# A change to a kernel

A Trainium2 kernel in raw Bass. Each change is traced through the code before it is run; then its result is given, and at the end why.

## The inputs

From the reference program:

~~~python
kernel_name = 'mk_vit_tower_d1_tok_img1024_r4_ce68cd'
~~~

The reference program's inputs, by name, type and shape:

~~~text
x: float32 [16, 256, 64, 2]
L0_tok_log_dt: float32 [256]
L0_tok_inv_A_real: float32 [256, 64]
L0_tok_A_imag: float32 [256, 64]
L0_tok_B_ri: float32 [256, 64, 2]
L0_attn_norm1_g: float32 [256]
L0_attn_norm1_b: float32 [256]
L0_attn_qkv_w: float32 [768, 256]
L0_attn_proj_w: float32 [256, 256]
L0_attn_proj_b: float32 [256]
L0_attn_norm2_g: float32 [256]
L0_attn_norm2_b: float32 [256]
L0_attn_fc1_w: float32 [1024, 256]
L0_attn_fc1_b: float32 [1024]
L0_attn_fc2_w: float32 [256, 1024]
L0_attn_fc2_b: float32 [256]
L0_ffn_Wq: float32 [256, 256]
L0_ffn_routers: float32 [255, 256]
L0_ffn_leaf_keys: float32 [256, 256]
L0_ffn_leaf_values: float32 [256, 256]
L0_ffn_Wout_w: float32 [256, 256]
L0_ffn_Wout_b: float32 [256]
~~~

## The kernel

This version passes the check below. Parts that the changes do not touch are left out, as marked.

~~~python
from contextlib import ExitStack
import concourse.bass as bass
from concourse import mybir
ALU = mybir.AluOpType
ACT = mybir.ActivationFunctionType
F32 = mybir.dt.float32
F32R = mybir.dt.float32r
P = 128
B, H, N, L = 16, 256, 64, 256
D = L
KD = D // P
HALVES = H // P
EPS = 1e-5
# ... lines 14 to 28 left out
TT = 4
GT = TT * P
GROUPS = B * H // GT
LAST = GROUPS - 1
HT = 256
# ... lines 34 to 38 left out
LEVELS = 8
LEAVES = 256
# ... lines 41 to 47 left out
CREDIT = 64
def vit_tower(nc, logdt, inv_ar, a_im, b_ri, c_ri, n1g, n1b, qkvT, projT, proj_b, n2g, n2b, fc1T, fc1_b,
              fc2T, fc2_b, wq, routersT, leafT, woutT, wout_b, consts, out):
    with ExitStack() as ctx:
# ... lines 52 to 100 left out
        leafh, leafl = (sb(f"leaf{x}", [P, KD, D], F32R) for x in "hl")
# ... lines 102 to 161 left out
        x2 = sb("x2", [P, TT, D])
# ... lines 163 to 169 left out
        h1 = sb("h1", [P, TT, D])
        x4 = sb("x4", [P, TT, D])
        o1 = sb("o1", [P, TT, D])
        x4Th, x4Tl = (sb(f"x4T{x}", [P, KD, GT], F32R) for x in "hl")
        th = sb("th", [P, TT, LEAVES])
        lpA = sb("lpA", [P, TT, LEAVES // 2])
        lpB = sb("lpB", [P, TT, LEAVES])
        lTh, lTl = (sb(f"lT{x}", [P, KD, GT], F32R) for x in "hl")
        outb = sb("outb", [P, TT, D])
        bst4 = sb("bst4", [P, TT, 6])
        mv4 = sb("mv4", [P, TT, 2])
        pst4 = sb("pst4", [P, 4, TT])
        assert max(cursor[0], phase1_end) <= nc.sbuf_usable_end, (cursor[0], phase1_end)
        PS = ps("PS", [P, 8, 512])
        def bank(b, w=512):
# ... lines 185 to 218 left out
        x4T, x4Thd, x4Tld, gtmm = (lsem(x) for x in ("x4T", "x4Thd", "x4Tld", "gtmm"))
        thdone, tree, lT, lThd, lTld = (lsem(x) for x in ("thdone", "tree", "lT", "lThd", "lTld"))
        lvmm, outdone, outst = (lsem(x) for x in ("lvmm", "outdone", "outst"))
        lf1, lga, lgl, lf2 = (lsem(x) for x in ("lf1", "lga", "lgl", "lf2"))
        zh1, zv4, zx4, zo1 = ([lsem(f"{x}{h}") for h in range(HALVES)] for x in ("zh1", "zv4", "zx4", "zo1"))
        zxT, zxh, zxl, zgt = ([lsem(f"{x}{h}") for h in range(HALVES)] for x in ("zxT", "zxh", "zxl", "zgt"))
        zth, ztr, zlT, zlh = ([lsem(f"{x}{h}") for h in range(HALVES)] for x in ("zth", "ztr", "zlT", "zlh"))
        zll, zlv, zout = ([lsem(f"{x}{h}") for h in range(HALVES)] for x in ("zll", "zlv", "zout"))
        block = ctx.enter_context(nc.Block())
        def last_bank(s):
            return PS[:, (0, 1, 4, 5)[s % 4], 0:HT]
        def last_slot(x, s):
            return x[:, s % 4 // 2, s % 2 * HT:(s % 2 + 1) * HT]
        def last_tiles(h):
            return slice(2 * h, 2 * h + 2)
        def last_x(x, h):
# ... lines 235 to 240 stand in the diff
            return (1, 6)[i]
        def sums_bank(c):
            return 7 if c % 2 and c not in (5, 7) else 0
        def sums_before(c):
            return max([x for x in range(c) if sums_bank(x) == sums_bank(c)], default=-1)
# ... lines 246 to 253 left out
        def three(pe, dst, ah, al, bh, bl, start, stop, **kw):
            pe.matmul(dst, ah, bh, start=start, stop=False, **kw)
            pe.matmul(dst, al, bh, start=False, stop=False, **kw)
            return pe.matmul(dst, ah, bl, start=False, stop=stop, **kw)
        @block.sync
        def _(sp):
            halves = [slice(r * N, (r + 1) * N) for r in range(2)]
            sp.dma_start(ldt[:, :], logdt.unsqueeze(0).to_broadcast([P, H])).then_inc(ld_exp, 16)
            for rows in halves:
                sp.dma_start(iar[rows, :], inv_ar).then_inc(ld_exp, 16)
            for r, rows in enumerate(halves):
                sp.dma_start(btab[rows, 0, :], b_ri[r]).then_inc(ld_b, 16)
                sp.dma_start(btab[rows, 1, :], b_ri[1 - r]).then_inc(ld_b, 16)
            sp.dma_start(const[:, :], consts).then_inc(ld_const, 16)
            for n, v in enumerate((n1g, n1b, n2g, n2b)):
                sp.dma_start(nrm[:, n, :], v).then_inc(ld_const, 16)
            sp.dma_start(fc1bias[:, :], fc1_b).then_inc(ld_const, 16)
            sp.dma_start(qkvraw[:, :, :], qkvT.rearrange("(k p) o -> p k o", p=P)).then_inc(ld_qkv, 16)
            for s in sems:
                sp.sem_inc(s, CREDIT)
            def load_c(it, par):
                n = 2 * it + par
                sp.wait_ge(c0done, CREDIT + n - 1)
                sp.wait_ge(wdone, CREDIT + 2 * n - 3)
                sp.dma_start(craw[:, par, 0, :, :], c_ri[:, :, bass.ds(n * CH, CH), :].rearrange(
                    "r n h c -> (r n) h c")).then_inc(cld[par], 16)
                sp.wait_ge(wdone, CREDIT + 2 * (n - 1))
                for r in range(2):
                    sp.dma_start(craw[r * N:(r + 1) * N, par, 1, :, :],
                                 c_ri[1 - r, :, bass.ds(n * CH, CH), :]).then_inc(crossld[par], 16)
            def load_h0(s):
                half, g = s // GROUPS, s % GROUPS
                sp.dma_start(h0[:, half, 2 * g:2 * g + 2, :],
                             h0s[half * P:(half + 1) * P, 2 * g:2 * g + 2].rearrange(
                                 "h c d a -> h c (d a)")).then_inc(h0ld[s], 16)
            def store_h0(n):
                sp.wait_ge(tokout, CREDIT + n + 1)
                sp.dma_start(h0s[n * CH:(n + 1) * CH].rearrange("(g f) c d a -> (f c d) g a", f=2),
                             tokev[:, n % 2, :, :]).then_inc(h0st[n % 2], 16)
            def store_q(s):
                sp.wait_ge(qdone, CREDIT + s + 1)
                x = slice(s // GROUPS * HT, (s // GROUPS + 1) * HT)
                sp.dma_start(qs[:, :, s % GROUPS, x].rearrange("k p x -> p k x"), qe[:, s % 2, :, :]).then_inc(qst[s % 2], 16)
            def load_weight(dst, src):
                sp.dma_start(dst, src.rearrange("(k p) o -> p k o", p=P)).then_inc(ld_w2, 16)
            for par in range(2):
                load_c(0, par)
            sp.wait_ge(pool_set, 1)
# ... lines 302 to 307 left out
            for par in range(2):
                sp.wait_ge(h0st[par], CREDIT + 16 * (PAIRS // 2))
# ... lines 310 to 321 left out
            for par in range(2):
                sp.wait_ge(h0st[par], CREDIT + 16 * PAIRS)
# ... lines 324 to 330 left out
            sp.wait_ge(dve_set, DVE_W1)
            sp.wait_ge(act_set, 4)
            for dst, src in ((pbias, proj_b), (fc2bias, fc2_b), (woutbias, wout_b)):
                sp.dma_start(dst[:, :], src.unsqueeze(0).to_broadcast([P, D])).then_inc(ld_bias, 16)
            def load_q(g):
                sp.wait_ge(attmm, CREDIT + g)
                for k in range(KD):
                    sp.dma_start(qf[:, k, :, :].rearrange("p t x -> p (t x)"),
                                 qs[k, :, bass.ds(g, 1), :].rearrange("p o x -> p (o x)")).then_inc(qfd, 16)
            def store_out(g):
                sp.wait_ge(outdone, CREDIT + 2 * (g + 1))
                for half in range(HALVES):
                    sp.dma_start(out[bass.ds(2 * g, 2), half * P:(half + 1) * P, :].rearrange("c p d -> p c d"),
                                 outb[:, 2 * half:2 * half + 2, :]).then_inc(outst, 16)
            for k in range(2):
                sp.wait_ge(qst[k], CREDIT + 16 * (GROUPS // 2 + 1))
# ... lines 347 to 353 left out
            for k in range(2):
                sp.wait_ge(qst[k], CREDIT + 16 * GROUPS)
            load_q(2)
            with sp.Fori(2, GROUPS - 1) as g:
                load_q(g + 1)
                store_out(g - 2)
# ... lines 360 to 369 stand in the diff
            def link(ins):
                count[0] += 1
                ins.then_inc(pool_set, 1)
                pool.wait_ge(pool_set, count[0])
            link(pool.memset(routraw[:, :, LEAVES - 1:LEAVES], 0.0))
            def rotated(outr, outi, ar, ai, br, bi, t):
                link(pool.tensor_tensor(outr, ar, br, ALU.mult))
                link(pool.tensor_tensor(t, ai, bi, ALU.mult))
                link(pool.tensor_tensor(outr, outr, t, ALU.subtract))
                link(pool.tensor_tensor(outi, ar, bi, ALU.mult))
                link(pool.tensor_tensor(t, ai, br, ALU.mult))
                link(pool.tensor_tensor(outi, outi, t, ALU.add))
# ... lines 382 to 386 left out
            def shifted(half):
                hs = slice(half * P, (half + 1) * P)
# ... lines 389 to 392 left out
            def rotate(it, par):
                n = 2 * it + par
                pool.wait_ge(tokmm, CREDIT + n - 1)
                for x, w in enumerate((Wa, Wb)):
# ... lines 397 to 403 left out
                    pool.tensor_tensor(w[:, par, :, :, 1:ND].rearrange("p h c d -> p d h c"), c, u,
                                       ALU.mult).then_inc(wdone, 1)
            def scales(s):
# ... lines 407 to 409 left out
                pool.tensor_scalar(pst[:, 0, :], v, EPS, None, ALU.add).then_inc(r1done, 1)
                pool.tensor_scalar(pst[:, 1, :], v, 1.0 + EPS, EPS * EPS, ALU.mult, ALU.add).then_inc(r1done, 1)
# ... lines 412 to 434 left out
            def rows(bias):
                return bias[:, :].unsqueeze(1).to_broadcast([P, TT, D])
            def add_proj_bias(g):
                pool.wait_ge(x1done, CREDIT + 4 * (g + 1))
                pool.tensor_tensor(x1[:, :, :], x1[:, :, :], rows(pbias), ALU.add).then_inc(x1b, 1)
            def rstd(g, stats, per, mv, pst, used, uses, done):
# ... lines 441 to 443 left out
                pool.tensor_scalar(pst[:, 0, :], mv[:, :, 1], EPS, None, ALU.add).then_inc(done, 1)
                pool.wait_ge(done, CREDIT + 3 * g + 1)
                pool.tensor_tensor(pst[:, 1, :], pst[:, 0, :], halfpow[:, 0, :], ALU.pow).then_inc(done, 1)
                pool.wait_ge(done, CREDIT + 3 * g + 2)
                pool.tensor_tensor(pst[:, 3, :], pst[:, 2, :], pst[:, 1, :], ALU.mult).then_inc(done, 1)
            def residual(g):
# ... lines 450 to 452 left out
                x = x2[:, :, :].rearrange("p (h c) d -> p h (c d)", h=HALVES)
                r_ = r.rearrange("p (h c) d -> p h (c d)", h=HALVES)
                apart(pool)
                pool.tensor_tensor(r_, h, x, ALU.add).then_inc(r2done, 1)
                pool.wait_ge(r2done, CREDIT + 2 * g + 1)
                apart(pool)
                pool.tensor_tensor(r, r, rows(fc2bias), ALU.add).then_inc(r2done, 1)
            def out_bias(g):
                pool.wait_ge(h1done, CREDIT + 11 * (g + 1))
                pool.wait_ge(outdone, CREDIT + 2 * g)
                pool.tensor_tensor(o1[:, :, :], h1[:, :, :], rows(woutbias), ALU.add).then_inc(o1done, 1)
            def turn(it, a, m):
# ... lines 465 to 470 left out
                if m:
                    rstd(it - 1, h1done, 11, mv4, pst4, x4done, 4, v4done)
# ... lines 473 to 475 left out
                pool.wait_ge(qst[k], CREDIT + 16 * GROUPS)
            turn(1, True, True)
            with pool.Fori(2, GROUPS) as it:
                turn(it, True, True)
# ... lines 480 to 492 stand in the diff
                pool.wait_ge(outdone, CREDIT + 2 * LAST)
                pool.tensor_tensor(o1[:, x, :], h1[:, x, :], woutbias[:, :].unsqueeze(1).to_broadcast([P, 2, D]),
                                   ALU.add).then_inc(zo1[h], 1)
            last_rstd(0)
# ... lines 497 to 500 left out
        def _(act):
# ... lines 502 to 512 left out
            act.activation(X[:, :, 0], btab[:, 0, :], ACT.Copy, scale=sgn[:, 1:2]).then_inc(b_out, 1)
            act.activation(Y[:, :, 0], btab[:, 1, :], ACT.Copy, scale=-2.0).then_inc(b_out, 1)
            act.wait_ge(dve_set, DVE_Z)
            act.activation(PS[:, 0, 0:H], pw[:, 0, 0, :], ACT.Square).then_inc(act_tab, 1)
            act.activation(m, pw[:, 0, 1, :], ACT.Square).then_inc(act_tab, 1)
            act.wait_ge(dve_set, DVE_Z + 3)
            for j in range(1, LOGS - 1):
# ... lines 520 to 523 left out
                act.activation(PS[:, 0, 0:H], power(j)[0], ACT.Square).then_inc(act_tab, 1)
# ... lines 525 to 531 left out
            for d in range(ND - 1):
                if d == 2:
                    act.wait_ge(dve_set, DVE_POWERS + 6)
                act.activation(U[:, 1, d, :], ui[:, d, :], ACT.Copy, scale=sgn[:, 0:1]).then_inc(u_out, 1)
# ... lines 536 to 580 left out
            def y_high(s):
                act.wait_ge(yT, CREDIT + s + 1)
                act.wait_ge(kvmm, CREDIT + 2 * (s - 1))
                for k in range(KD):
                    y = PS[:, 4, k * HT:(k + 1) * HT]
                    act.activation(y, y, ACT.Identity, bias=nrm[:, 1, k:k + 1], scale=nrm[:, 0, k:k + 1]).then_inc(
# ... lines 587 to 595 left out
            def kv_parts(s, i):
# ... lines 597 to 600 left out
                act.activation(ke[:, i, :], PS[:, b, 0:D], ACT.Exp).then_inc(kvact, 1)
                act.activation(kr[:, i, :], PS[:, b, 0:D], ACT.Relu).then_inc(kvact, 1)
# ... lines 603 to 607 left out
                act.activation(v, PS[:, b, D:2 * D].rearrange("p (k c) -> p k c", k=KD), ACT.Copy).then_inc(kvact, 1)
# ... lines 609 to 625 left out
            act.activation(b1add[:, :], PS[:, 0, 0:JH], ACT.Copy).then_inc(b1copied, 1)
# ... lines 627 to 663 left out
            act.activation(leafh[:, :, :], leafraw[:, :, :], ACT.Copy, scale=2.0 ** -LEVELS).then_inc(act_set, 1)
            for s in range(CHUNKS - FIRST + 2, SPREAD):
                step(s)
            def high(dst, b, made, g, used, uses, done):
                act.wait_ge(made, CREDIT + g + 1)
                act.wait_ge(used, CREDIT + uses)
                for k in range(KD):
                    act.activation(dst(k), bank(b + k), ACT.Copy).then_inc(done, 1)
            def gelu(g, j):
                n = JH * g + j
                act.wait_ge(f1mm, CREDIT + n + 1)
                act.activation(bank(j % 2), bank(j % 2), ACT.Gelu, bias=fc1bias[:, j:j + 1]).then_inc(gact, 1)
# ... lines 676 to 678 left out
            def remake_x1(g):
                act.wait_ge(x2done, CREDIT + 11 * g)
                for t in range(TT):
                    m, r = (mr[:, x, t // 2, bass.ds(2 * g + t % 2, 1)] for x in range(2))
                    h = h0[:, t // 2, bass.ds(2 * g + t % 2, 1), :].rearrange("p o d -> p (o d)")
                    act.activation(x1[:, t, :], h, ACT.Identity, bias=m, scale=r).then_inc(x1done, 1)
            def normalize(dst, x, pst, g, scale, used, uses, done):
                act.wait_ge(scale, CREDIT + 3 * (g + 1))
                act.wait_ge(used, CREDIT + uses)
                for t in range(TT):
                    act.activation(dst[:, t, :], x[:, t, :], ACT.Identity, bias=pst[:, 3, t:t + 1],
                                   scale=pst[:, 1, t:t + 1]).then_inc(done, 1)
            def turn(it, a, m, f):
# ... lines 692 to 708 left out
                if f:
                    act.wait_ge(gtmm, CREDIT + it - 1)
                    act.wait_ge(tree, CREDIT + 16 * (it - 2))
                    for b in range(2):
                        act.activation(th[:, 2 * b:2 * b + 2, :], bank(6 + b), ACT.Tanh, scale=0.5).then_inc(
# ... lines 714 to 722 left out
                if f:
                    high(lambda k: lTh[:, k, :], 6, lT, it - 2, lvmm, it - 2, lThd)
# ... lines 725 to 730 left out
            act.activation(fc1h[:, 0, :], fc1raw[:, 0, :], ACT.Copy, scale=nrm[:, 2, 0:1]).then_inc(act_set, 1)
            step(SPREAD + 2)
            act.activation(fc1h[:, 1, :], fc1raw[:, 1, :], ACT.Copy, scale=nrm[:, 2, 1:2]).then_inc(act_set, 1)
            act.activation(fc2h[:, :, :], fc2raw[:, :, :], ACT.Copy).then_inc(act_set, 1)
            step(SPREAD + 3)
            normalize(xh2, x2, pst2, 0, v2done, attT, 1, xh2done)
# ... lines 737 to 745 left out
            def last_gelu(s):
                j = s % JH
                act.wait_ge(lf1, CREDIT + s + 1)
                act.activation(last_bank(s), last_bank(s), ACT.Gelu, bias=fc1bias[:, j:j + 1]).then_inc(lga, 1)
# ... lines 750 to 755 left out
            def normalize_tiles(first):
                act.wait_ge(v4done, CREDIT + 3 * LAST)
                act.wait_ge(x4T, CREDIT + LAST - 1)
                for t in (first, first + 1):
                    act.activation(x4[:, t, :], h1[:, t, :], ACT.Identity, bias=pst4[:, 3, t:t + 1],
                                   scale=pst4[:, 1, t:t + 1]).then_inc(x4done, 1)
            def tanh():
                act.wait_ge(gtmm, CREDIT + LAST)
# ... lines 764 to 783 stand in the diff
                act.activation(last_x(lTh, h), last_out(h), ACT.Copy).then_inc(zlh[h], 1)
            last_gelu(0)
            last_gelu(1)
            last_gelu(2)
            normalize_tiles(0)
# ... lines 789 to 791 left out
            high(lambda k: x4Th[:, k, :], 6, x4T, LAST - 1, gtmm, LAST - 1, x4Thd)
            last_gelu(5)
            last_gelu(6)
            last_gelu(7)
            tanh()
            last_gelu(8)
# ... lines 798 to 804 stand in the diff
            last_gelu(14)
# ... lines 806 to 815 stand in the diff
            count = [0]
            def link(ins):
                count[0] += 1
                ins.then_inc(dve_set, 1)
                dve.wait_ge(dve_set, count[0])
# ... lines 821 to 832 left out
            link(dve.scalar_tensor_tensor(zr, ea, -0.5, dt, ALU.mult, ALU.mult))
            dve.wait_ge(ld_aim, 16 * 2)
            link(dve.scalar_tensor_tensor(zi, aim[:, :], 0.5, dt, ALU.mult, ALU.mult))
            link(dve.tensor_scalar(omz, zr, -1.0, 1.0, ALU.mult, ALU.add))
            link(dve.scalar_tensor_tensor(nr, zr, 1.0, omz, ALU.add, ALU.mult))
            dve.wait_ge(act_tab, 4)
            tt(den, den, t0, ALU.add)
            tt(nr, nr, t0, ALU.subtract)
            link(dve.reciprocal(t1, den))
            tt(pw[:, 0, 0, :], nr, t1, ALU.mult)
            link(dve.scalar_tensor_tensor(pw[:, 0, 1, :], zi, 2.0, t1, ALU.mult, ALU.mult))
            assert count[0] == DVE_Z, count[0]
            link(dve.scalar_tensor_tensor(pw[:, 1, 1, :], pw[:, 0, 0, :], 2.0, pw[:, 0, 1, :], ALU.mult, ALU.mult))
            dve.wait_ge(act_tab, 6)
            tt(pw[:, 1, 0, :], PS[:, 0, 0:H], base[:, 9, :], ALU.subtract)
            tt(base[:, 10, :], PS[:, 0, 0:H], base[:, 9, :], ALU.add)
            for j in range(1, LOGS - 1):
                (wr, wi), (dr, di) = power(j), power(j + 1)
                link(dve.scalar_tensor_tensor(di, wr, 2.0, wi, ALU.mult, ALU.mult))
                dve.wait_ge(act_tab, 6 + 2 * j)
                link(dve.scalar_tensor_tensor(dr, PS[:, 0, 0:H], 2.0, base[:, 10 - j % 2, :], ALU.mult, ALU.subtract))
            assert count[0] == DVE_POWERS, count[0]
            t = PS[:, 2, 0:H]
            for to, op, first, second in ((U[:, 0, 2, :], ALU.subtract, 0, 1), (ui[:, 2, :], ALU.add, 1, 0)):
                (ar, ai), (br, bi) = power(6), power(7)
                tt(t, ai, (br, bi)[second], ALU.mult)
                tt(to, ar, (br, bi)[first], ALU.mult)
# ... lines 860 to 874 left out
            def products(n, b):
# ... lines 876 to 880 left out
                for r, (e, to) in enumerate(((Er, Ma), (Ei, Mb[:, :, :, :]))):
                    x = xy[:, :, r, :].unsqueeze(3).to_broadcast([P, CH, NA, EX])
                    w = e[:, bass.ds(n * CH, CH), :].unsqueeze(2).to_broadcast([P, CH, NA, EX])
                    dve.tensor_tensor(to, x, w, ALU.mult).then_inc(vdone, 1)
            def product_sums(n, par):
# ... lines 886 to 889 left out
                dve.tensor_tensor(M[:, par, :, :, 1:NE], Ma, Mb[:, :, :, :], ALU.add).then_inc(vdone, 1)
# ... lines 891 to 908 left out
            def norm1_apply(s):
# ... lines 910 to 912 left out
                for i in range(2):
                    dve.tensor_scalar(xh[:, s % 2 * 2 + i, :], tile(s, i), mv1[:, s, i, 0:1],
                                      pst1[:, s, 3, i:i + 1], ALU.subtract, ALU.mult).then_inc(xh1, 1)
                m, r = (mr[:, x, s // GROUPS, image(s, 0):image(s, 0) + 2] for x in range(2))
                r1 = pst1[:, s, 2, :]
                dve.scalar_tensor_tensor(m, mv1[:, s, :, 0], -1.0, r1, ALU.mult, ALU.mult).then_inc(xh1, 1)
                dve.tensor_copy(r, r1).then_inc(xh1, 1)
            def y_low(s):
                dve.wait_ge(kvmm, CREDIT + 2 * (s - 1))
                dve.wait_ge(yhd, CREDIT + s + 1)
                dve.tensor_tensor(yl[:, s % 2, :, :].rearrange("p k x -> p (k x)"), bank(4),
                                  yh[:, s % 2, :, :].rearrange("p k x -> p (k x)").bitcast(F32),
                                  ALU.subtract).then_inc(yld, 1)
            def q_elu(s):
                dve.wait_ge(qact, CREDIT + 2 * (s + 1))
                q = qe[:, s % 2, :, :]
                dve.scalar_tensor_tensor(q, q, 1.0, qr[:, :, :], ALU.min, ALU.add).then_inc(qdone, 1)
            def k_elu(s, i):
# ... lines 931 to 938 left out
                dve.scalar_tensor_tensor(k, e, 1.0, r, ALU.min, ALU.add).then_inc(kdone, 1)
            def kv_mask(c):
# ... lines 941 to 943 left out
                dve.tensor_tensor(m[:, :, 0:P], new[:, :, 0:P], mask.unsqueeze(1).to_broadcast([P, KD, P]),
                                  ALU.mult).then_inc(kvdone, 1)
                dve.tensor_tensor(m[:, :, P:QW], new[:, :, P:P + 1].to_broadcast([P, KD, HPB]),
                                  mask8.unsqueeze(1).to_broadcast([P, KD, HPB]), ALU.mult).then_inc(kvdone, 1)
# ... lines 948 to 1043 left out
            def residual2(g, bank0=4):
# ... lines 1045 to 1048 left out
                for b in range(2):
                    dve.tensor_tensor(x2[:, 2 * b:2 * b + 2, :], PS[:, bank0 + b, :].rearrange("p (t d) -> p t d", t=2),
                                      x1[:, 2 * b:2 * b + 2, :], ALU.add).then_inc(x2done, 1)
                stats(x2, bst2, mv2, pst2, x2done, CREDIT + 11 * g + 2)
            def gelu_low(g, j):
# ... lines 1054 to 1056 left out
                dve.tensor_tensor(gl[:, j % 2, :], bank(j % 2), gh[:, j % 2, :].bitcast(F32),
                                  ALU.subtract).then_inc(gldone, 1)
            def leaf_probabilities(g, first, last):
                k = CREDIT + 16 * g
                if first == 0:
                    dve.wait_ge(tree, k)
                    dve.wait_ge(thdone, CREDIT + 2 * (g + 1))
                    dve.wait_ge(lT, CREDIT + g)
                    dve.tensor_scalar(lpA[:, :, 1:2], th[:, :, 0:1], 1.0, None, ALU.add).then_inc(tree, 1)
                    dve.tensor_scalar(lpA[:, :, 0:1], th[:, :, 0:1], -1.0, 1.0, ALU.mult, ALU.add).then_inc(
                        tree, 1)
                for level in range(max(first, 1), last):
# ... lines 1069 to 1072 left out
                    dve.wait_ge(tree, k + 2 * level)
                    dve.scalar_tensor_tensor(pairs[:, :, :, 1], th[:, :, n - 1:2 * n - 1], 1.0, nodes,
                                             ALU.add, ALU.mult).then_inc(tree, 1)
                    dve.wait_ge(tree, k + 2 * level + 1)
                    dve.scalar_tensor_tensor(pairs[:, :, :, 0], nodes, 2.0, pairs[:, :, :, 1],
                                             ALU.mult, ALU.subtract).then_inc(tree, 1)
            def finish(g):
                dve.wait_ge(lvmm, CREDIT + g + 1)
                dve.wait_ge(o1done, CREDIT + g + 1)
                dve.wait_ge(outst, CREDIT + 32 * g)
                for b in range(2):
                    dve.tensor_tensor(outb[:, 2 * b:2 * b + 2, :],
                                      PS[:, 6 + b, :].rearrange("p (t d) -> p t d", t=2),
                                      o1[:, 2 * b:2 * b + 2, :], ALU.add).then_inc(outdone, 1)
            def after_mlp(g, more):
# ... lines 1088 to 1092 left out
                for b in range(2):
                    dve.tensor_tensor(h1[:, 2 * b:2 * b + 2, :], PS[:, 2 + b, :].rearrange("p (t d) -> p t d", t=2),
                                      r[:, 2 * b:2 * b + 2, :], ALU.add).then_inc(h1done, 1)
# ... lines 1096 to 1142 left out
            link(dve.scalar_tensor_tensor(fc1l[:, 0, :], fc1raw[:, 0, :], nrm[:, 2, 0:1], fc1h[:, 0, :].bitcast(F32),
                                          ALU.mult, ALU.subtract))
# ... lines 1145 to 1147 left out
            link(dve.scalar_tensor_tensor(fc1l[:, 1, :], fc1raw[:, 1, :], nrm[:, 2, 1:2], fc1h[:, 1, :].bitcast(F32),
                                          ALU.mult, ALU.subtract))
            step(SPREAD + 3)
            for j in range(2):
                w = slice(j * JH // 2, (j + 1) * JH // 2)
                tt(fc2l[:, w, :], fc2raw[:, w, :], fc2h[:, w, :].bitcast(F32), ALU.subtract)
# ... lines 1154 to 1167 left out
            def last_gelu_low(s):
# ... lines 1169 to 1173 left out
                dve.tensor_tensor(last_slot(gl, s), last_bank(s), last_slot(gh, s).bitcast(F32),
                                  ALU.subtract).then_inc(lgl, 1)
            def last_h1(h):
                x = last_tiles(h)
# ... lines 1178 to 1181 left out
                dve.tensor_tensor(h1[:, x, :], last_out(h), r2[:, LAST % 2, x, :], ALU.add).then_inc(zh1[h], 1)
                dve.wait_ge(zh1[h], CREDIT + 1)
                for t in (2 * h, 2 * h + 1):
                    dve.bn_stats(bst4[:, t, :], h1[:, t, :]).then_inc(zh1[h], 1)
                dve.wait_ge(zh1[h], CREDIT + 3)
# ... lines 1187 to 1206 stand in the diff
                    nodes = src[:, x, 0:n]
                    dve.wait_ge(done, CREDIT + 2 * level)
                    dve.scalar_tensor_tensor(pairs[:, :, :, 1], th[:, x, n - 1:2 * n - 1], 1.0, nodes,
                                             ALU.add, ALU.mult).then_inc(done, 1)
                    dve.wait_ge(done, CREDIT + 2 * level + 1)
                    dve.scalar_tensor_tensor(pairs[:, :, :, 0], nodes, 2.0, pairs[:, :, :, 1],
                                             ALU.mult, ALU.subtract).then_inc(done, 1)
            def last_leaf_low(h):
                dve.wait_ge(zlh[h], CREDIT + 1)
                dve.wait_ge(lvmm, CREDIT + LAST)
# ... lines 1217 to 1227 stand in the diff
            for s in range(5, 8):
                last_gelu_low(s)
            leaf_probabilities(LAST - 1, 0, 4)
            last_gelu_low(8)
            last_gelu_low(9)
# ... lines 1233 to 1236 left out
            leaf_probabilities(LAST - 1, 6, LEVELS)
            last_gelu_low(12)
            last_gelu_low(13)
            last_x4_low(0)
            last_gelu_low(14)
# ... lines 1242 to 1254 stand in the diff
            def tokens(n, par, b):
                pe.wait_ge(wdone, CREDIT + 2 * (n + 1))
                pe.wait_ge(c0done, CREDIT + n + 1)
                pe.wait_ge(m0done, CREDIT + n + 1)
                pe.wait_ge(vdone, CREDIT + 3 * (n + 1))
                for i in range(CH):
                    rows = slice(64 * (i % 2), 64 * (i % 2) + 64)
                    dst = PS[rows, b, (i // 2) * SH:(i // 2 + 1) * SH]
                    for x, w in enumerate((Wa, Wb)):
                        mm = pe.matmul(dst, w[:, par, i, :, :].rearrange("p c d -> p (c d)"),
                                       M[:, par, i, :, :].rearrange("p a e -> p (a e)"), start=x == 0, stop=x == 1)
                mm.then_inc(tokmm, 1)
            def transposes(src, b, done):
                for k in range(KD):
                    for t in range(TT):
                        mm = pe.transpose(PS[:, b + k, t * P:(t + 1) * P], src[:, t, k * P:(k + 1) * P], ident)
                mm.then_inc(done, 1)
            def y_transposes(s):
                pe.wait_ge(xh1, CREDIT + 4 * s + 2)
                pe.wait_ge(yld, CREDIT + s)
                for k in range(KD):
                    for i in range(2):
                        mm = pe.transpose(PS[:, 4, k * HT + i * P:k * HT + (i + 1) * P],
                                          xh[:, s % 2 * 2 + i, k * P:(k + 1) * P], ident)
                mm.then_inc(yT, 1)
            def q_products(s):
# ... lines 1281 to 1283 left out
                for o in range(KD):
                    w = slice(o * P, (o + 1) * P)
                    for k in range(KD):
                        mm = three(pe, PS[:, 5, o * HT:(o + 1) * HT], qkvh[:, k, w], qkvl[:, k, w], yh[:, s % 2, k, :],
                                   yl[:, s % 2, k, :], k == 0, k == KD - 1)
                mm.then_inc(qmm, 1)
            def kv_products(s, i):
                x = slice(i * P, (i + 1) * P)
                pe.wait_ge(kvact, CREDIT + 3 * (2 * s + i - 1))
                for k in range(KD):
                    mm = three(pe, bank(kv_bank(i)), yh[:, s % 2, k, x], yl[:, s % 2, k, x], qkvh[:, k, D:3 * D],
                               qkvl[:, k, D:3 * D], k == 0, k == KD - 1)
                mm.then_inc(kvmm, 1)
            def kv_sums(c):
# ... lines 1298 to 1301 left out
                for half in range(HALVES):
                    for k in range(KD):
                        key = (kvm[:, c, k, 0:P], kt[:, i, k * P:(k + 1) * P])[half]
                        value = (vt0[:, c, k, :], vt[:, i, k, :])[half]
                        mm = pe.matmul(PS[:, sums_bank(c), k * (P + 1):(k + 1) * (P + 1)], key, value,
                                       start=half == 0 and k == 0, stop=half == 1, skip_group_check=True)
                mm.then_inc(ksmm, 1)
# ... lines 1309 to 1312 left out
            for o in range(KD):
                for k in range(KD):
                    mm = pe.matmul(PS[:, 4, o * LEAVES:(o + 1) * LEAVES], wqraw[:, k, o * P:(o + 1) * P],
                                   routraw[:, k, :], start=k == 0, stop=k == KD - 1)
            mm.then_inc(pe_set, 1)
            for o in range(KD):
                for k in range(KD):
                    mm = pe.matmul(PS[:, 5, o * D:(o + 1) * D], leafraw[:, k, o * P:(o + 1) * P], woutraw[:, k, :],
                                   start=k == 0, stop=k == KD - 1)
            mm.then_inc(pe_set, 1)
            for j in range(JH):
                for k in range(KD):
                    mm = pe.matmul(PS[:, 0, j:j + 1], fc1raw[:, k, j * P:(j + 1) * P], nrm[:, 3, k:k + 1],
                                   start=k == 0, stop=k == KD - 1)
            mm.then_inc(pe_set, 1)
# ... lines 1328 to 1360 left out
            def attention(g, banks=(4, 5, 6)):
                pe.wait_ge(qfd, CREDIT + 32 * (g + 1))
                pe.wait_ge(x2Tld, CREDIT + KD * g)
                pe.wait_ge(outdone, CREDIT + 2 * (g - 2))
                for t in range(TT):
                    for k in range(KD):
                        r = t * KD + k
                        kv = kvm[:, bass.ds(2 * g + t % 2, 1), k, :].rearrange("p o x -> p (o x)")
# ... lines 1369 to 1381 stand in the diff
                    pe.wait_ge(x2Tld, CREDIT + KD * (g + 1))
                    pe.wait_ge(x2Thd, CREDIT + KD * (g + 1))
                pe.wait_ge(gldone, CREDIT + n - 1)
                w = slice(j * P, (j + 1) * P)
                buf = bass.ds(g % 2, 1)
                for k in range(KD):
                    xh_, xl_ = (x[:, buf, k, :].rearrange("p o t -> p (o t)") for x in (x2Th, x2Tl))
                    mm = three(pe, bank(j % 2), fc1h[:, k, w], fc1l[:, k, w], xh_, xl_, k == 0, k == KD - 1)
                mm.then_inc(f1mm, 1)
            def fc2(g, j):
# ... lines 1392 to 1396 left out
                for t in range(TT):
                    x = slice(t * P, (t + 1) * P)
                    mm = three(pe, PS[:, 2 + t // 2, (t % 2) * D:(t % 2 + 1) * D], gh[:, j % 2, x],
                               gl[:, j % 2, x], fc2h[:, j, :], fc2l[:, j, :], j == 0 and t % 2 == 0,
                               j == JH - 1, skip_group_check=True)
                mm.then_inc(f2mm, 1)
            def turn(it, a, m, f):
# ... lines 1404 to 1418 left out
                if f:
                    pe.wait_ge(x4done, CREDIT + 4 * (it - 1))
                    pe.wait_ge(outdone, CREDIT + 2 * (it - 2))
                    transposes(x4, 6, x4T)
# ... lines 1423 to 1486 left out
            def last_fc1(s):
# ... lines 1488 to 1497 left out
                for k in range(KD):
                    mm = three(pe, last_bank(s), fc1h[:, k, w], fc1l[:, k, w], x2Th[:, LAST % 2, k, x],
                               x2Tl[:, LAST % 2, k, x], k == 0, k == KD - 1)
                mm.then_inc(lf1, 1)
            def last_fc2(s):
# ... lines 1503 to 1507 left out
                for t in range(2):
                    x = slice(t * P, (t + 1) * P)
                    mm = three(pe, last_out(h)[:, t, :], last_slot(gh, s)[:, x], last_slot(gl, s)[:, x],
                               fc2h[:, j, :], fc2l[:, j, :], j == 0 and t == 0, j == JH - 1, skip_group_check=True)
                mm.then_inc(lf2, 1)
            def last_transposes(src, h, done):
                for k in range(KD):
                    for t in range(2):
                        mm = pe.transpose(PS[:, 2 + h, k * HT + t * P:k * HT + (t + 1) * P],
                                          src[:, 2 * h + t, k * P:(k + 1) * P], ident)
                mm.then_inc(done, 1)
            def last_rows_out(h, ah, al, wh, wl, done):
# ... lines 1520 to 1528 stand in the diff
            def last_gate(h):
                pe.wait_ge(zxh[h], CREDIT + 1)
                pe.wait_ge(zxl[h], CREDIT + 1)
                last_rows_out(h, x4Th, x4Tl, gateh, gatel, zgt[h])
# ... lines 1533 to 1535 left out
            def last_leaf(h):
                pe.wait_ge(zlh[h], CREDIT + 1)
                pe.wait_ge(zll[h], CREDIT + 1)
                last_rows_out(h, lTh, lTl, leafh, leafl, zlv[h])
# ... lines 1540 to 1548 left out
            transposes(x4, 6, x4T)
# ... lines 1550 to 1555 left out
            rows_out(6, x4Th, x4Tl, gateh, gatel, gtmm)
# ... lines 1557 to 1566 left out
            pe.wait_ge(tree, CREDIT + 16 * LAST)
            transposes(lpB, 6, lT)
            last_fc2(13)
            last_fc2(14)
            last_fc2(15)
# ... lines 1572 to 1579 stand in the diff
            last_lT(1)
            last_leaf(1)
def kernel(**inputs):
    import numpy as np
    import concourse.bacc as bacc
# ... lines 1585 to 1625 left out
~~~

## The check

Each version is built for the chip and then run in the instruction-level simulator with its race detector on. The run must end, and the outputs must be finite and agree with the reference within bounds. A version can fail by a data race, a semaphore race, a deadlock, NaN or inf, wrong values, a read of memory that it has not written, or a refusal by the build. The simulator fills memory that was never written with NaN and refuses most reads of bytes that still belong to an earlier tile.

## Change 1, to the kernel above

~~~diff
--- before.py
+++ after.py
@@ -235,6 +235,8 @@
             return x[:, :, h * HT:(h + 1) * HT]
         def last_out(h):
             return PS[:, 2 + h, :].rearrange("p (t d) -> p t d", t=2)
+        def last_rows(h, t):
+            return PS[:, (0, 1, 4, 5)[2 * h + t], 0:D]
         def image(s, i):
             return 2 * (s % GROUPS) + i
         def kv_bank(i):
@@ -360,10 +362,11 @@
             store_out(GROUPS - 3)
             store_out(GROUPS - 2)
             for half in range(HALVES):
-                sp.wait_ge(zout[half], CREDIT + 1)
-                sp.dma_start(out[2 * LAST:2 * LAST + 2, half * P:(half + 1) * P, :].rearrange("c p d -> p c d"),
-                             outb[:, last_tiles(half), :]).then_inc(outst, 16)
-            sp.wait_ge(outst, CREDIT + 32 * GROUPS)
+                for c in range(2):
+                    sp.wait_ge(zout[half], CREDIT + c + 1)
+                    sp.dma_start(out[2 * LAST + c, half * P:(half + 1) * P, :],
+                                 x2[:, 2 * half + c, :]).then_inc(outst, 16)
+            sp.wait_ge(outst, CREDIT + 32 * LAST + 64)
         @block.gpsimd
         def _(pool):
             count = [0]
@@ -480,13 +483,11 @@
             residual(LAST)
             def last_rstd(h):
                 x = last_tiles(h)
-                pool.wait_ge(zh1[h], CREDIT + 6)
+                pool.wait_ge(zh1[h], CREDIT + 5)
                 pool.wait_ge(x4done, CREDIT + 4 * LAST)
-                pool.tensor_scalar(pst4[:, 0, x], mv4[:, x, 1], EPS, None, ALU.add).then_inc(zv4[h], 1)
+                pool.tensor_scalar(pst4[:, 0, x], mv4[:, x, 1], 4.0, 4.0 * EPS, ALU.mult, ALU.add).then_inc(zv4[h], 1)
                 pool.wait_ge(zv4[h], CREDIT + 1)
                 pool.tensor_tensor(pst4[:, 1, x], pst4[:, 0, x], halfpow[:, 0, x], ALU.pow).then_inc(zv4[h], 1)
-                pool.wait_ge(zv4[h], CREDIT + 2)
-                pool.tensor_tensor(pst4[:, 3, x], pst4[:, 2, x], pst4[:, 1, x], ALU.mult).then_inc(zv4[h], 1)
             def last_out_bias(h):
                 x = last_tiles(h)
                 pool.wait_ge(zh1[h], CREDIT + 1)
@@ -764,20 +765,23 @@
                 act.wait_ge(tree, CREDIT + 16 * (LAST - 1))
                 for b in range(2):
                     act.activation(th[:, 2 * b:2 * b + 2, :], bank(6 + b), ACT.Tanh, scale=0.5).then_inc(thdone, 1)
-            def last_normalize(h):
-                act.wait_ge(zv4[h], CREDIT + 3)
+            def last_centered(h):
+                act.wait_ge(zh1[h], CREDIT + 6)
                 act.wait_ge(x4T, CREDIT + LAST)
                 for t in (2 * h, 2 * h + 1):
-                    act.activation(x4[:, t, :], h1[:, t, :], ACT.Identity, bias=pst4[:, 3, t:t + 1],
-                                   scale=pst4[:, 1, t:t + 1]).then_inc(zx4[h], 1)
+                    act.activation(x4[:, t, :], h1[:, t, :], ACT.Identity, bias=pst4[:, 2, t:t + 1],
+                                   scale=1.0).then_inc(zx4[h], 1)
             def last_x4_high(h):
                 act.wait_ge(zxT[h], CREDIT + 1)
                 act.wait_ge(gtmm, CREDIT + LAST)
                 act.activation(last_x(x4Th, h), last_out(h), ACT.Copy).then_inc(zxh[h], 1)
             def last_tanh(h):
-                act.wait_ge(zgt[h], CREDIT + 1)
+                act.wait_ge(zv4[h], CREDIT + 2)
                 act.wait_ge(tree, CREDIT + 16 * LAST)
-                act.activation(th[:, last_tiles(h), :], last_out(h), ACT.Tanh, scale=0.5).then_inc(zth[h], 1)
+                for t in range(2):
+                    act.wait_ge(zgt[h], CREDIT + t + 1)
+                    act.activation(th[:, 2 * h + t, :], last_rows(h, t), ACT.Tanh,
+                                   scale=pst4[:, 1, 2 * h + t:2 * h + t + 1]).then_inc(zth[h], 1)
             def last_leaf_high(h):
                 act.wait_ge(zlT[h], CREDIT + 1)
                 act.wait_ge(lvmm, CREDIT + LAST)
@@ -798,7 +802,7 @@
             last_gelu(9)
             last_gelu(10)
             last_gelu(11)
-            last_normalize(0)
+            last_centered(0)
             last_gelu(12)
             last_gelu(13)
             last_x4_high(0)
@@ -806,10 +810,9 @@
             last_gelu(15)
             high(lambda k: lTh[:, k, :], 6, lT, LAST - 1, lvmm, LAST - 1, lThd)
             last_tanh(0)
-            last_normalize(1)
             last_x4_high(1)
+            last_tanh(1)
             last_leaf_high(0)
-            last_tanh(1)
             last_leaf_high(1)
         @block.vector
         def _(dve):
@@ -1187,20 +1190,27 @@
                 for t in (2 * h, 2 * h + 1):
                     dve.bn_aggr(mv4[:, t, :], bst4[:, t, :]).then_inc(zh1[h], 1)
                 dve.wait_ge(zh1[h], CREDIT + 5)
-                dve.tensor_scalar(pst4[:, 2, x], mv4[:, x, 0], -1.0, None, ALU.mult).then_inc(zh1[h], 1)
+                if h == 0:
+                    dve.tensor_scalar(pst4[:, 2, x], mv4[:, x, 0], -1.0, None, ALU.mult).then_inc(zh1[h], 1)
+                else:
+                    dve.wait_ge(x4T, CREDIT + LAST)
+                    for t in (2 * h, 2 * h + 1):
+                        dve.tensor_scalar(x4[:, t, :], h1[:, t, :], mv4[:, t, 0:1], None,
+                                          ALU.subtract).then_inc(zx4[h], 1)
             def last_x4_low(h):
                 dve.wait_ge(zxh[h], CREDIT + 1)
                 dve.wait_ge(gtmm, CREDIT + LAST)
                 dve.tensor_tensor(last_x(x4Tl, h), last_out(h), last_x(x4Th, h).bitcast(F32),
                                   ALU.subtract).then_inc(zxl[h], 1)
-            def last_tree(h):
+            def last_tree(h, first, last):
                 x = last_tiles(h)
                 done = ztr[h]
-                dve.wait_ge(zth[h], CREDIT + 1)
-                dve.wait_ge(lT, CREDIT + LAST)
-                dve.tensor_scalar(lpA[:, x, 1:2], th[:, x, 0:1], 1.0, None, ALU.add).then_inc(done, 1)
-                dve.tensor_scalar(lpA[:, x, 0:1], th[:, x, 0:1], -1.0, 1.0, ALU.mult, ALU.add).then_inc(done, 1)
-                for level in range(1, LEVELS):
+                if first == 0:
+                    dve.wait_ge(zth[h], CREDIT + 2)
+                    dve.wait_ge(lT, CREDIT + LAST)
+                    dve.tensor_scalar(lpA[:, x, 1:2], th[:, x, 0:1], 1.0, None, ALU.add).then_inc(done, 1)
+                    dve.tensor_scalar(lpA[:, x, 0:1], th[:, x, 0:1], -1.0, 1.0, ALU.mult, ALU.add).then_inc(done, 1)
+                for level in range(max(first, 1), last):
                     n = 2 ** level
                     src, dst = ((lpA, lpB), (lpB, lpA))[level % 2 == 0]
                     pairs = dst[:, x, 0:2 * n].rearrange("p t (n s) -> p t n s", s=2)
@@ -1217,11 +1227,11 @@
                 dve.tensor_tensor(last_x(lTl, h), last_out(h), last_x(lTh, h).bitcast(F32),
                                   ALU.subtract).then_inc(zll[h], 1)
             def last_finish(h):
-                x = last_tiles(h)
-                dve.wait_ge(zlv[h], CREDIT + 1)
                 dve.wait_ge(zo1[h], CREDIT + 1)
-                dve.wait_ge(outst, CREDIT + 32 * LAST)
-                dve.tensor_tensor(outb[:, x, :], last_out(h), o1[:, x, :], ALU.add).then_inc(zout[h], 1)
+                for t in range(2):
+                    dve.wait_ge(zlv[h], CREDIT + t + 1)
+                    dve.tensor_tensor(x2[:, 2 * h + t, :], last_rows(h, t), o1[:, 2 * h + t, :],
+                                      ALU.add).then_inc(zout[h], 1)
             for s in range(5):
                 last_gelu_low(s)
             low(lambda k: x4Tl[:, k, :], lambda k: x4Th[:, k, :], 6, gtmm, LAST - 1, x4Thd, LAST - 1, x4Tld)
@@ -1242,13 +1252,14 @@
             last_gelu_low(15)
             low(lambda k: lTl[:, k, :], lambda k: lTh[:, k, :], 6, lvmm, LAST - 1, lThd, LAST - 1, lTld)
             last_h1(1)
-            last_tree(0)
+            last_tree(0, 0, 4)
             last_x4_low(1)
+            last_tree(0, 4, LEVELS)
+            last_tree(1, 0, LEVELS)
+            last_leaf_low(0)
             finish(LAST - 1)
-            last_leaf_low(0)
-            last_tree(1)
+            last_leaf_low(1)
             last_finish(0)
-            last_leaf_low(1)
             last_finish(1)
         @block.tensor
         def _(pe):
@@ -1369,13 +1380,14 @@
                         mm = pe.matmul(PS[:, banks[r // 3], (r % 3) * QW:(r % 3 + 1) * QW], qf[:, k, t, :], kv,
                                        start=True, stop=True)
                 mm.then_inc(attmm, 1)
-            def rows_out(b, ah, al, wh, wl, done):
-                for t in range(TT):
+            def rows_out(b, ah, al, wh, wl, done, tiles=range(TT)):
+                for t in tiles:
                     x = slice(t * P, (t + 1) * P)
                     for k in range(KD):
                         mm = three(pe, PS[:, b + t // 2, (t % 2) * D:(t % 2 + 1) * D], ah[:, k, x], al[:, k, x],
                                    wh[:, k, :], wl[:, k, :], k == 0, k == KD - 1)
-                mm.then_inc(done, 1)
+                if TT - 1 in tiles:
+                    mm.then_inc(done, 1)
             def fc1(g, j):
                 n = JH * g + j
                 if j == 0:
@@ -1520,9 +1532,9 @@
                 for t in range(2):
                     x = slice(h * HT + t * P, h * HT + (t + 1) * P)
                     for k in range(KD):
-                        mm = three(pe, last_out(h)[:, t, :], ah[:, k, x], al[:, k, x], wh[:, k, :], wl[:, k, :],
+                        mm = three(pe, last_rows(h, t), ah[:, k, x], al[:, k, x], wh[:, k, :], wl[:, k, :],
                                    k == 0, k == KD - 1)
-                mm.then_inc(done, 1)
+                    mm.then_inc(done, 1)
             def last_x4(h):
                 pe.wait_ge(zx4[h], CREDIT + 2)
                 last_transposes(x4, h, zxT[h])
@@ -1572,8 +1584,9 @@
             last_gate(0)
             pe.wait_ge(lTld, CREDIT + KD * LAST)
             pe.wait_ge(lThd, CREDIT + KD * LAST)
-            rows_out(6, lTh, lTl, leafh, leafl, lvmm)
+            rows_out(6, lTh, lTl, leafh, leafl, lvmm, range(2))
             last_x4(1)
+            rows_out(6, lTh, lTl, leafh, leafl, lvmm, range(2, TT))
             last_gate(1)
             last_lT(0)
             last_leaf(0)
~~~

### Trace

1. Hunks in order.
 - `last_rows(h, t)`: banks 0, 1 for h=0 and 4, 5 for h=1, columns 0:256.
 - Sync: four output DMAs from `x2` instead of two from `outb`; `zout`, final `outst` count.
 - Pool `last_rstd`: waits `zh1` 5, computes 4·var+4·EPS and its power, drops the `pst4[:, 3]` product.
 - ACT: `last_centered` (bias `pst4[:, 2]`, scale 1), `last_tanh` per tile with a pointer scale, reordered tail.
 - DVE: `last_h1(1)` writes `x4` itself; `last_tree` is split; `last_finish` writes `x2`; `finish(LAST - 1)` moves later.
 - PE: `rows_out` takes tiles; the last rows go to `last_rows`, one increment per tile; `rows_out` is split around `last_x4(1)`.

2. Arithmetic. Is the moved rstd still exact? The old value was tanh(0.5·gate((h1−mean)·rstd)). The gate is linear over columns and its output partition is the token, so a per-token scale commutes. `pst4[:, 0, x]` is 4(var+EPS); `halfpow` turned var+EPS into rstd, so it holds −0.5, and the power gives 0.5·rstd. `scale=pst4[:, 1, 2*h+t:...+1]` is [128,1] fp32 for tile 2h+t. The Trainium skill (ScalarE) lets scale be a per-partition pointer. The values agree.

3. `zh1` counts. h=0: add 1, two `bn_stats` 3, two `bn_aggr` 5, `tensor_scalar` 6. `last_centered(0)` waits 6. h=1 ends at 5; Pool waits 5 for both halves, so nothing waits for a sixth count on h=1. While Pool writes rows 0 and 1 of `pst4`, DVE may write row 2 for h=0: different bytes, and the read of `pst4[:, 2]` by Pool has gone. `pst4[:, 3, x]` for the last group has lost its only reader. `zv4` reaches 2, which `last_tanh` awaits.

4. `x4` for h=1, now from DVE. Could it overwrite rows still being transposed? `dve.wait_ge(x4T, CREDIT + LAST)` is 64+7, met only by the seventh `transposes(x4, 6, x4T)`, and that one waited for ACT's writes. `mv4[:, t, 0:1]` is ready by the wait on 5. `zx4[1]` gets two increments from DVE only, `zx4[0]` two from ACT only; `last_x4` waits 2. Closed.

5. Banks 0, 1, 4, 5 held the last gelu chunks. The last users are s=12, 13, 14, 15. `last_gate(0)` follows `last_fc2(15)` on PE. That matmul reads `gl` of slot 15, which `last_gelu_low(15)` writes with `.then_inc(lgl, 1)`; its own waits are in left-out lines, yet the operand cannot be read properly without them. DVE's low parts read the banks in order and come after ACT's gelu, so all four banks are idle by then.

6. Do PE and a reader meet in one bank? `last_gate(0)` t=0 writes bank 0 and raises `zgt[0]` to 65; ACT reads bank 0 while PE writes bank 1. `start=k == 0` clears bits in its own bank only, which fits the Trainium skill on PSUM. `last_leaf(0)` rewrites 0 and 1 after `zlh[0]`, `zll[0]`; these follow `last_lT(0)`, the whole tree of half 0, hence `zth[0]` at 66, hence both tanh reads. Half 1 has the same chain on 4 and 5. `last_finish` reads bank 0 at `zlv[0]` 65 while PE is in bank 1. No collision.

7. Banks 2 and 3. They now hold fc2 results, then `x4` transposes, then `lpB` transposes. `last_lT(1)` follows `last_gate(1)`, which waited `zxh[1]` and `zxl[1]`, so both readers of the `x4` transposes are done. Bank 2 is covered by `last_gate(0)` likewise.

8. Split `rows_out`. range(2) fills bank 6 with no increment; range(2, 4) fills bank 7 and increments `lvmm` once, since 3 is in the range. `finish(6)` and the `lTh`, `lTl` overwrites wait `lvmm` 64+7. The Trainium skill has matmuls complete in program order, so the count covers both banks.

9. Can the moved `finish(LAST - 1)` deadlock? Pool's `last_out_bias` waits `outdone` 64+14, which that finish gives; it now stands behind `last_tree(1, 0, LEVELS)`, which needs `zth[1]`, `zv4[1]`, thus `last_rstd(1)`. If Pool ran an output bias before `last_rstd(1)`, the ring would close. The left-out Pool lines do not show the order. The earlier version settles it: its finish stood behind `last_x4_low(1)`, needing `zxh[1]`, `zx4[1]` and `zv4[1]` at 67, again `last_rstd(1)`; with the opposite order that version would itself hang. So `last_rstd(1)` comes first.

10. The rest of the chain. DVE `last_h1(1)` gives `zx4[1]`; PE `last_x4(1)` gives `zxT[1]`; ACT, past `last_tanh(0)`, gives `zxh[1]`; DVE tree(0) levels 0 to 3 need only `zth[0]`, then `last_x4_low(1)` gives `zxl[1]`; PE `last_gate(1)`; ACT `last_tanh(1)`; DVE tree(0) to 8, then tree(1). PE `last_lT(0)` needs only tree(0). ACT `last_leaf_high(0)` sits after `last_tanh(1)`, which needs no leaf result. Then DVE `last_leaf_low(0)`, finish, `last_leaf_low(1)`: that needs `last_lT(1)`, behind `last_leaf(0)`, whose inputs are already made. Every wait is satisfiable.

11. Split tree. Level 0 adds 2 and each level adds 2; resuming at level 4 waits 64+8, the count after levels 0 to 3. Level 6 writes 128 columns of `lpA`, level 7 fills 256 of `lpB`. Half 1 uses tiles 2:4, so PE's reading of `lpB` tiles 0:2 is disjoint.

12. `x2` as output buffer. Who still reads it? Pool's `residual(LAST)` reads it to make `r2`; `last_h1` consumes `r2`, so the residual is over before DVE reaches `last_finish` (its waits are in left-out lines, unchanged). ACT's normalisation read it before fc1. The removed `outst` wait guarded `outb`, which the last group no longer touches. Each DMA waits `zout[half]` at 64+c+1 and sends tile 2·half+c to `out[14 + c, ...]`, the old image order. Four DMAs add 64 after 32·7: the final wait is the full total. `finish(6)` waits 64+192 and precedes all four, so they cannot meet it early.

13. Forecast. The riskiest accesses are the write of `x2` and the gate rows in the old gelu banks; `r2` through `last_h1` closes the first, `last_fc2(15)` before `last_gate(0)` the second. The late finish closes by step 9. A pass is expected, with the left-out waits as the residual doubt.

Verdict before the run: it passes the check (chance of passing: 88 in 100).

### Result

The version passed the check. It also gave the right result on a Trainium2 chip.

## Why change 1 passed

A near version failed with a data race:

~~~text
PsumBankConflict: PSUM bank conflict (core 0): DVE READ(PS) and the earlier PE WRITE(PS) both use PSUM bank 3, partitions 0-31, and nothing orders them: the earlier instruction is PE instruction #3144 and engine DVE is only synchronized with PE instructions through #3138.
Prior Instruction I-5545 :  PE Matmult out=[dt.float32@PS_set+1792:[[4096, 128], [1, 256]]] in=[dt.float32r@leafl_73_set+256:[[512, 128], [1, 256]], dt.float32r@lTh_138_set+896:[[1024, 128], [1, 128]]] start_tensor_calc=False stop_tensor_calc=True tile_size=(128, 128) tile_position=(0, 0)  update:S[zlv1]++1
[cut]
~~~

From that version to this one:

~~~diff
--- before.py
+++ after.py
@@ -236,4 +236,6 @@
         def last_out(h):
             return PS[:, 2 + h, :].rearrange("p (t d) -> p t d", t=2)
+        def last_rows(h, t):
+            return PS[:, (0, 1, 4, 5)[2 * h + t], 0:D]
         def image(s, i):
             return 2 * (s % GROUPS) + i
@@ -775,9 +777,9 @@
                 act.activation(last_x(x4Th, h), last_out(h), ACT.Copy).then_inc(zxh[h], 1)
             def last_tanh(h):
-                act.wait_ge(zgt[h], CREDIT + 2)
                 act.wait_ge(zv4[h], CREDIT + 2)
                 act.wait_ge(tree, CREDIT + 16 * LAST)
                 for t in range(2):
-                    act.activation(th[:, 2 * h + t, :], last_out(h)[:, t, :], ACT.Tanh,
+                    act.wait_ge(zgt[h], CREDIT + t + 1)
+                    act.activation(th[:, 2 * h + t, :], last_rows(h, t), ACT.Tanh,
                                    scale=pst4[:, 1, 2 * h + t:2 * h + t + 1]).then_inc(zth[h], 1)
             def last_leaf_high(h):
@@ -1229,5 +1231,5 @@
                 for t in range(2):
                     dve.wait_ge(zlv[h], CREDIT + t + 1)
-                    dve.tensor_tensor(x2[:, 2 * h + t, :], last_out(h)[:, t, :], o1[:, 2 * h + t, :],
+                    dve.tensor_tensor(x2[:, 2 * h + t, :], last_rows(h, t), o1[:, 2 * h + t, :],
                                       ALU.add).then_inc(zout[h], 1)
             for s in range(5):
@@ -1531,5 +1533,5 @@
                     x = slice(h * HT + t * P, h * HT + (t + 1) * P)
                     for k in range(KD):
-                        mm = three(pe, last_out(h)[:, t, :], ah[:, k, x], al[:, k, x], wh[:, k, :], wl[:, k, :],
+                        mm = three(pe, last_rows(h, t), ah[:, k, x], al[:, k, x], wh[:, k, :], wl[:, k, :],
                                    k == 0, k == KD - 1)
                     mm.then_inc(done, 1)
~~~

The change makes `last_rows_out` increment once per tile, and `last_finish` starts on tile 0 at `CREDIT + 1`, while PE may still be writing tile 1. This is safe because of `PS[:, (0, 1, 4, 5)[2 * h + t], 0:D]`: the two tiles of a half lie in different banks.

The near version used `last_out(h)[:, t, :]`, with both tiles in bank 2+h. The message shows it. The write at `PS_set+1792` is 3·512+256, so it is bank 3, tile 1 of half 1, and it carries `S[zlv1]++1`. DVE was synchronized only through #3138. The write is #3144, six later, which is tile 1's two k steps of three matmuls. The DVE read is likely tile 0's add in `last_finish(1)`, after zlv1's first increment.

The rule, in the message and in the Trainium skill's PSUM page: two engines may not use one bank and quadrant unordered, even at disjoint columns. The kernel before the change also kept both tiles in one bank, but incremented once, after both. The near `last_tanh` waited for `zgt[h]` at `CREDIT + 2`, which covered the gate. The skill page predicts `PSUM_COLLISION` on a chip where the near version's two accesses coincide in time; no chip run of it is shown.

The trace in hindsight. The forecast was right. Step 6 decided it, by separate banks per tile.

Step 6 is false in "last_finish reads bank 0 at zlv[0] 65 while PE is in bank 1": DVE does `last_leaf_low(1)` first, which needs `zlh[1]`, and PE issues `last_lT(1)` after `last_leaf(0)`, so both tiles are written by then. The real overlap is half 1, banks 4 and 5.

Step 10 is false in "levels 0 to 3 need only `zth[0]`": the code also has `dve.wait_ge(lT, CREDIT + LAST)`.

Steps 2 (the value in `halfpow`), 5, 10 (`last_lT`) and 12 rested on left-out lines. Step 9 inferred Pool's order from the earlier version. The pass bears these out for this build.

To carry over. When one completion count is split into a count per tile so that a reader can start early, check that the tile being read and the tile still being written lie in different PSUM banks, not merely different columns.
